# A change to a kernel

A Trainium2 kernel in raw Bass. Each change is traced through the code before it is run; then its result is given, and at the end why.

## The inputs

The reference program's inputs, by name, type and shape:

~~~text
x: float32 [64, 64, 1024]
itok_B_4_50: int32 [64]
itok_B_0_15: int32 [64]
L0_cond_A: float32 [64, 1024, 16]
L0_cond_B: float32 [64, 16, 1024]
L0_cond2_weights: float32 [16, 64, 64]
L0_ffn_W_base: float32 [1024, 1024]
L0_ffn_b_base: float32 [1024]
L0_ffn_W_router: float32 [8, 1024]
L0_ffn_A_stack: float32 [8, 16, 1024]
L0_ffn_B_stack: float32 [8, 1024, 16]
~~~

## The kernel

This version passes the check below. Parts that the changes do not touch are left out, as marked.

~~~python
from contextlib import ExitStack
import concourse.bass as bass
import numpy as np
from concourse import mybir
F32 = mybir.dt.float32
F32R = mybir.dt.float32r
I32 = mybir.dt.int32
U32 = mybir.dt.uint32
ALU = mybir.AluOpType
ACT = mybir.ActivationFunctionType
P = 128
NS, C, L = 64, 64, 1024
R = 16
E = 8
NT = NS * C // P
SPT = P // C
GS = P // R
NG = NS // GS
TPG = NT // NG
KC = L // P
Q = L // 4
H = L // 2
TR = SPT * R
STK = 3 * TR
HW = E * R + E
NCE = Q + 2
LAG = 2
U = 4
RB = 3
NSEL = 5
LORA_SCALE = 2.0
TALL = P + 1 + E
SMALL = TALL + P + STK
DCOLS = 2 * NCE + 6 * Q + NCE
KCOLS = 5 * Q
def constants():
    def cos(n):
        return np.cos(2 * np.pi * (n % L) / L)
    def sin(n):
        s = np.sin(2 * np.pi * (n % L) / L)
# ... lines 41 to 44 left out
    l = np.arange(Q)[:, None]
    ce = np.zeros((Q, NCE))
    ce[:, :Q] = cos(l * even)
    ce[:, Q] = cos(l[:, 0] * Q)
    se = sin(l * even)
    se[:, P] = sin(l[:, 0] * Q)
# ... lines 51 to 53 left out
    so[0] = sin(Q * odd)
    mid = np.zeros((P, NCE))
    mid[0, :Q] = np.rint(cos(Q * even))
    mid[0, Q] = 1.0
    def chunks(m):
        return [m[:P], m[P:]]
    dft = np.concatenate([*chunks(ce), *chunks(se), *chunks(co), *chunks(so), mid], axis=1)
    c = np.arange(Q)
    wt = np.full((P, 1), 2.0 / L)
    w0 = wt.copy()
    w0[0] = 1.0 / L
    fe, fo = 2 * i[:, None], 2 * i[:, None] + 1
    d_odd, d_even = 2 * c + 1, 2 * c + 2
    q = np.zeros((P, Q))
    q[0] = 2.0 / L * np.rint(cos(Q * d_even))
    back = np.concatenate([w0 * cos(fe * d_even), wt * cos(fo * d_even),
                           w0 * cos(fe * d_odd), wt * cos(fo * d_odd), q], axis=1)
    small = np.zeros((P, SMALL))
    small[:, :P] = np.eye(P)
    small[:, P] = np.arange(P) * 2 * L + 1
    small[:, P + 1:TALL] = np.arange(E)
    small[:TR, TALL:TALL + P] = (np.arange(TR)[:, None] // R) == (np.arange(P)[None, :] // C)
    small[:TR, TALL + P:] = np.tile(np.eye(TR), 3)
    return {"dft": dft.astype(np.float32), "back": back.astype(np.float32),
            "small": small.astype(np.float32)}
def build(nc, x, attn_ids, mix_ids, ad_a, ad_b, mix_w, w_base, b_base, w_router, a_stack, b_stack,
          dft, back, small, out):
    with ExitStack() as ctx:
        def sb(name, shape, dt=F32):
            return ctx.enter_context(nc.sbuf_tensor(name, shape, dt))
        y2_d = [nc.dram_tensor(f"y2_d{u}", (P * 2 * L, 1), F32, kind="Internal").ap() for u in range(U)]
        const = sb("const", [P, SMALL])
        ident = const[:, 0:P]
        rowbase = const[:, P:P + 1]
        iota8 = const[:, P + 1:TALL]
        mask = const[0:TR, TALL:TALL + P]
        repeat = const[0:TR, TALL + P:SMALL]
        ids = const[TR:TR + 1, TALL:TALL + 2 * NS].bitcast(I32)
        wt_hi = sb("wt_hi", [P, KC, L], F32R)
        wt_lo = sb("wt_lo", [P, KC, L], F32R)
        aw = sb("aw", [P, KC, HW])
        bs_hi = sb("bs_hi", [P, L], F32R)
        bs_lo = sb("bs_lo", [P, L], F32R)
        back_hi = sb("back_hi", [P, 5, Q], F32R)
        back_lo = sb("back_lo", [P, 4, Q], F32R)
        bias = sb("bias", [P, L])
        dft_m = sb("dft_m", [P, DCOLS])
        tiles(nc, locals())
def wait_apart(eng, regs, holds, *waits):
    if all(isinstance(value, int) for _, value in waits):
        regs = []
    else:
        for reg, (_, value) in zip(regs, waits):
            eng.reg_mov(reg, value)
        eng.wait_ge(*holds)
    for n, (sem, value) in enumerate(waits):
        eng.wait_ge(sem, regs[n] if regs else value)
def tiles(nc, v):
    x, out, y2_d = v["x"], v["out"], v["y2_d"]
    ident, mask, repeat, rowbase, iota8 = v["ident"], v["mask"], v["repeat"], v["rowbase"], v["iota8"]
    ids, bias, dft_m = v["ids"], v["bias"], v["dft_m"]
    wt_hi, wt_lo, aw = v["wt_hi"], v["wt_lo"], v["aw"]
    bs_hi, bs_lo, back_hi, back_lo = v["bs_hi"], v["bs_lo"], v["back_hi"], v["back_lo"]
    with ExitStack() as ctx:
# ... lines 118 to 123 left out
        row = [sb(f"row{u}", [P, L]) for u in range(U)]
        adapter = [sb(f"adapter{k}", [STK, 2 * L], F32R) for k in range(2)]
        mix = [sb(f"mix{u}", [P, P]) for u in range(U)]
        turn = sb("turn", [P, L])
        xt = turn[:, :].rearrange("p (k c) -> p k c", k=KC)
        x2 = turn[:, :].rearrange("p (k r) -> p k r", k=KC)
        sq = turn[:, :].rearrange("p (a b h r) -> p a b h r", a=2, b=2, h=2)
        pw = [turn[:, a * 2 * 2 * P:a * 2 * 2 * P + 2 * P] for a in range(2)]
        s_t = sb("s_t", [STK, P], F32R)
        eo = sb("eo", [P, 5, P])
        bx = eo[0:TR, 0, :]
# ... lines 135 to 137 left out
        y = sb("y", [P, L])
        corr0 = [sb(f"corr0_{k}", [P, 1]) for k in range(2)]
        rolled = [sb(f"rolled{n}", [P, L]) for n in range(RB)]
# ... lines 141 to 162 left out
        comb = sb("comb", [P, 2, E])
        combine = sb("combine", [P, E])
        ht_hi = sb("ht_hi", [P, P], F32R)
        ht_lo = sb("ht_lo", [P, P], F32R)
        x2_hi = sb("x2_hi", [P, KC, P], F32R)
        x2_lo = sb("x2_lo", [P, KC, P], F32R)
        r1 = sb("r1", [P, L])
        a_raw = r1[:, :].rearrange("p (s j r) -> p s j r", s=GS, j=KC)
        at = r1
        r2 = sb("r2", [P, 2 * (H + 1)])
        a_perm = r2[:, 0:L].rearrange("p (j c) -> p j c", j=KC)
        fold1 = r2[:, :].rearrange("p (a l) -> p a l", a=2)
        r3 = sb("r3", [P, L])
        fold2 = r3[:, :].rearrange("p (a l) -> p a l", a=4)
        b_raw = r3
        ft = sb("ft", [P, KC, P])
        bt = sb("bt", [P, KC, P])
        g_hi = sb("g_hi", [P, 2, L], F32R)
        g_lo = sb("g_lo", [P, 2, L], F32R)
        t_ps, x_ps, o_ps = ps("t_ps", L), ps("x_ps", L), ps("o_ps", L)
        h_ps, c_ps = ps("h_ps", 512), ps("c_ps", 512)
        ht_ps = h_ps[:, 256:256 + P]
        bx_ps = c_ps[0:TR, P:2 * P]
        s_ps = c_ps[0:STK, 0:P]
        small_in = sem("small_in")
        ids_in = sem("ids_in")
        dft_in = sem("dft_in")
        back_in = sem("back_in")
        st_in = sem("st_in")
        bias_in = sem("bias_in")
        w_in = [sem(f"w_in{n}") for n in range(RB)]
# ... lines 194 to 199 left out
        rolled_in = [sem(f"rolled_in{n}") for n in range(RB)]
# ... lines 201 to 203 left out
        st_out = sem("st_out")
        bs_l = sem("bs_l")
        back_h = sem("back_h")
        back_l = sem("back_l")
        w_ps = sem("w_ps")
        w_h = sem("w_h")
        w_l = sem("w_l")
        a_side = sem("a_side")
        at_ps = sem("at_ps")
        at_out = sem("at_out")
# ... lines 214 to 221 left out
        bt_ps = sem("bt_ps")
        bt_out = sem("bt_out")
# ... lines 224 to 255 left out
        cleared = sem("cleared")
# ... lines 257 to 260 left out
        SUMS = NSEL + 1
        holds = (cleared, 1)
        a_st, r_st = row[3], row[1]
        b_st = row[2][:, :].rearrange("p (e j r) -> p e j r", e=E, j=KC)
        def slots(eng, slot):
            for s in range(U):
                slot(s, s % U, s // U)
            with eng.Fori(1, NG - 1) as i:
                for u in range(U):
                    slot(i * U + u, u, i)
            for s in range(NT - U, NT + LAG):
                slot(s, s % U, s // U)
        def has_attn(s):
            return not isinstance(s, int) or s < NT
        def has(t):
            return not isinstance(t, int) or 0 <= t < NT
        def from_first(t):
            return not isinstance(t, int) or t > 0
        def has_group(g):
            return not isinstance(g, int) or g < NG
        def before(u, i, n):
# ... lines 282 to 287 stand in the diff
            x_t = x.rearrange("(t b) c l -> t (b c) l", b=SPT)
# ... lines 289 to 295 stand in the diff
                for s in range(GS):
                    n = sample_id(g * GS + s, NS - 1)
                    if s == 0 and from_first(g):
# ... lines 299 to 310 stand in the diff
                    sp.wait_ge(out_saved[u], i * 16)
                elif t == 1:
                    sp.wait_ge(st_ps, 2)
                sp.dma_start(row[u][:, :], x_t[bass.ds(t, 1)].rearrange("o p l -> (o p) l")
                             ).then_inc(row_in[u], 16)
            def load_adapter(t, u, i):
                if u == 0:
                    wait_apart(sp, regs, holds, (g_h, 2 * i + 2), (g_lo_at, i + 1), (g_lo_sp, i + 1))
                if not isinstance(t, int) or t >= 2:
                    sp.wait_ge(y_mm, t - 1)
                k = u % 2
                for n, src in enumerate((g_hi, g_lo, g_hi)):
                    sp.dma_start(adapter[k][n * TR:(n + 1) * TR, :].bitcast(F32),
                                 src[u * TR:(u + 1) * TR, :, :].bitcast(F32).rearrange("p a l -> p (a l)")
                                 ).then_inc(adapter_in[k], 16)
            def load_mix(t, u):
                for b in range(SPT):
                    n = sample_id(t * SPT + b + NS, v["mix_w"].shape[0] - 1)
                    sp.dma_start(mix[u][b * C:(b + 1) * C, b * C:(b + 1) * C],
                                 v["mix_w"][bass.ds(n, 1)].rearrange("o c d -> (o c) d")
                                 ).then_inc(mix_in[u], 16)
            def slot(s, u, i):
                un, in_ = (u + 1) % U, i + (u + 1) // U
                if has_attn(s + 1):
                    load_adapter(s + 1, un, in_)
                    load_row(s + 1, un, in_)
                    load_mix(s + 1, un)
                if u == 3 and has_group(i + 2):
                    load_a(i + 2)
                if u == 1 and has_group(i + 1):
                    load_b(i + 1)
                if has_attn(s):
                    sp.wait_ge(y_out, s + 1)
                    y2 = y2_d[u].rearrange("(p l) o -> p (l o)", p=P)
                    for h in range(2):
                        sp.dma_start(y2[:, h * L:(h + 1) * L], y[:, :]).then_inc(y_saved, 16)
                t = s - LAG
                if has(t):
                    ut, it = before(u, i, LAG)
                    sp.wait_ge(out_add, t + 1)
                    sp.dma_start(out_t[bass.ds(t, 1)].rearrange("o p l -> (o p) l"), row[ut][:, :]
# ... lines 352 to 385 stand in the diff
        @blk.tensor
        def _(pe):
            def three(dst, pairs, start, stop):
                n, last = 0, None
                todo = [(a, b) for (ah, al), (bh, bl) in pairs for a, b in ((ah, bh), (ah, bl), (al, bh))]
                for a, b in todo:
                    last = pe.matmul(dst, a, b, start=start and n == 0, stop=stop and n == len(todo) - 1)
                    n += 1
                return last
            def transposed(dst, chunks):
                for n, src in enumerate(chunks):
                    last = pe.transpose(dst[:, n * P:(n + 1) * P], src, ident)
                return last
            def a_transposed(g):
                pe.wait_ge(a_side, g + 1)
# ... lines 401 to 407 stand in the diff
                if not odd:
                    pe.wait_ge(ft_out, g + 1)
                def mm(dst, c, at0, width, start=False, stop=False):
                    return pe.matmul(dst, ft[:, c, :], dft_m[:, at0:at0 + width], start=start, stop=stop,
                                     skip_group_check=True)
                ev, od = x_ps[:, 0:512], x_ps[:, 512:1024]
                sines = 2 * NCE
                if not odd:
                    mm(ev[:, 0:NCE], 0, 0, NCE, start=True)
                    mm(ev[:, 0:NCE], 1, NCE, NCE)
                    mm(ev[:, 0:NCE], 4, DCOLS - NCE, NCE)
                    mm(ev[:, Q:2 * Q], 4, sines, Q)
                    mm(ev[:, Q:2 * Q], 5, sines + Q, Q, stop=True)
                    return
                mm(od[:, 0:Q], 2, sines + 2 * Q, Q, start=True)
# ... lines 423 to 431 stand in the diff
                    if from_first(s):
                        pe.wait_ge(y_free, s)
                for c in range(4 * half, 4 * half + 4):
                    last = pe.transpose(t_ps[:, c * P:(c + 1) * P], row[u][:, c * P:(c + 1) * P], ident)
                last.then_inc(xt_ps, 1)
            def b_times_x(s, u, i):
                if u == 0:
                    pe.wait_ge(bt_out, i + 1)
                if from_first(s):
                    pe.wait_ge(top_step, TOPS * (s - 1) + 2)
                for c in range(KC):
                    if c % 4 == 0:
                        pe.wait_ge(xt_out, 2 * s + 1 + c // 4)
                    last = pe.matmul(bx_ps, bt[:, c, u * TR:(u + 1) * TR], xt[:, c, :],
                                     start=c == 0, stop=c == KC - 1)
                last.then_inc(bx_mm, 1)
            def bx_repeated(s):
                pe.wait_ge(bx_out, s + 1)
                pe.matmul(s_ps, repeat, bx, start=True, stop=True).then_inc(s_mm, 1)
            def spectrum(s, u, i):
# ... lines 452 to 454 left out
                for c in range(KC):
                    last = pe.matmul(t_ps[:, c * P:(c + 1) * P], adapter[u % 2][:, L + c * P:L + (c + 1) * P],
                                     s_t[:, :], start=True, stop=True)
                last.then_inc(spec_mm, 1)
            def adapter_out(s, u):
                pe.wait_ge(sq_out, s + 1)
                for h in range(2):
                    last = pe.matmul(t_ps[:, h * 512:(h + 1) * 512], s_t[:, :],
                                     adapter[u % 2][:, h * 512:(h + 1) * 512], start=True, stop=True)
                last.then_inc(y_mm, 1)
            def correlation(s):
# ... lines 466 to 469 left out
                three(c_ps[:, 0:Q], [pair(2), pair(3)], True, True)
                three(c_ps[:, Q:2 * Q], [pair(0), pair(1)], True, False)
                pe.matmul(c_ps[:, Q:2 * Q], eo_hi[:, 4, :], back_hi[:, 4, :], start=False, stop=False)
                pe.matmul(c_ps[:, Q:2 * Q], eo_lo[:, 4, :], back_hi[:, 4, :], start=False, stop=True
                          ).then_inc(corr_mm, 1)
            def mixed(t, u, i):
                pe.wait_ge(mix_in[u], (i + 1) * 32)
                pe.wait_ge(sum_step, SUMS * t + SUMS)
                for c in range(KC):
                    last = pe.matmul(x_ps[:, c * P:(c + 1) * P], row[u][:, c * P:(c + 1) * P], mix[u][:, :],
# ... lines 480 to 482 left out
            def project(t):
                if from_first(t):
                    pe.wait_ge(ht_l, t)
                for c in range(KC):
                    if c % 4 == 0:
                        pe.wait_ge(x2_f, 2 * t + 1 + c // 4)
                    last = pe.matmul(h_ps[:, 0:HW], x2[:, c, :], aw[:, c, :], start=c == 0, stop=c == KC - 1)
                last.then_inc(h_mm, 1)
            def h_transposed(t):
                pe.wait_ge(hc_out, t + 1)
                pe.transpose(ht_ps, hc, ident).then_inc(ht_mm, 1)
            def base(t, c):
                if c % 4 == 0:
                    pe.wait_ge(x2_l, 2 * t + 1 + c // 4)
                if c == 0 and from_first(t):
                    pe.wait_ge(out_add, t)
                for h in range(2):
                    cols = slice(h * 512, (h + 1) * 512)
                    three(o_ps[:, cols], [((x2_hi[:, c, :], x2_lo[:, c, :]),
                                           (wt_hi[:, c, cols], wt_lo[:, c, cols]))], c == 0, False)
            def experts(t):
                pe.wait_ge(ht_l, t + 1)
                for h in range(2):
                    cols = slice(h * 512, (h + 1) * 512)
# ... lines 507 to 515 stand in the diff
                    if ffn:
                        base(t, c)
                    if c < 2 and attn:
                        x_transposed(s, u, i, c)
                    if c == 2 and attn:
                        b_times_x(s, u, i)
                    if c == 2 and u in (0, 2) and prep and ffn:
# ... lines 523 to 528 stand in the diff
                        bx_repeated(s)
                    if c == 3 and u == 2 and prep:
                        a_spectrum(g, False)
                    if c == 4 and attn:
                        spectrum(s, u, i)
                    if c == 4 and u == 2 and prep:
                        a_spectrum(g, True)
                    if c == 4 and u == 3 and prep:
                        b_transposed(g)
                    if c == 6 and u == 1 and prep:
                        fold_transposed(g)
                    if c == 5 and attn:
                        adapter_out(s, u)
                if ffn:
                    experts(t)
                if has(s - 1):
                    if prep and u == 0:
                        pe.wait_ge(at_out, 2 * g + 2)
                    if prep and u == 1:
                        pe.wait_ge(ft_out, g + 1)
                    if prep and u == 2:
                        pe.wait_ge(g_h, 2 * g + 2)
                        pe.wait_ge(g_lo_sp, g + 1)
                    if prep and u == 3:
                        pe.wait_ge(bt_out, g + 1)
                    mixed(s - 1, *before(u, i, 1))
                if attn:
                    correlation(s)
            pe.wait_ge(small_in, 32)
            pe.wait_ge(st_in, 48)
            for k in range(KC):
                at0 = (k // 3) * 512 + (k % 3) * HW
                dst = t_ps[:, at0:at0 + HW] if k < 6 else c_ps[:, (k - 6) * HW:(k - 5) * HW]
                pe.transpose(dst[:, 0:P], a_st[:, k * P:(k + 1) * P], ident)
                last = pe.transpose(dst[:, P:HW], r_st[0:E, k * P:(k + 1) * P], ident[0:E, 0:E])
# ... lines 564 to 596 stand in the diff
            def copy(dst, src):
                return act.activation(dst, src, ACT.Copy)
            def flat(ap, rule):
                return ap.rearrange(rule)
            def side_by_side(src):
                return copy(a_perm.rearrange("p j (s r) -> p j s r", s=GS), src.rearrange("p s j r -> p j s r"))
            def a_beside(g):
                act.wait_ge(a_in, (g + 1) * 16 * GS)
                if from_first(g):
                    act.wait_ge(f2, 5 * g)
                else:
                    act.wait_ge(st_ps, 2)
                side_by_side(a_raw).then_inc(a_side, 1)
            def a_out(g):
                act.wait_ge(at_ps, g + 1)
                act.wait_ge(a_side, g + 1)
                for b in range(2):
                    copy(at[:, :].rearrange("q (p j) -> q j p", j=KC)[:, 4 * b:4 * b + 4, :],
                         x_ps[:, b * 512:(b + 1) * 512].rearrange("q (j p) -> q j p", j=4)).then_inc(at_out, 1)
            def fold_out(g):
                act.wait_ge(ft_ps, g + 1)
                copy(ft[:, :, :].rearrange("p k c -> p (k c)"), x_ps[:, :]).then_inc(ft_out, 1)
            def a_high(g, u, i):
                act.wait_ge(at_out, 2 * g + 2)
                if from_first(g):
                    act.wait_ge(adapter_in[(u + 1) % 2], adapter_loads(u + 1, i))
                copy(g_hi[:, 0, :], at[:, :]).then_inc(g_h, 1)
            def spectrum_high(g):
                act.wait_ge(sp_ps, g + 1)
                copy(g_hi[:, 1, :], x_ps[:, :]).then_inc(g_h, 1)
# ... lines 627 to 635 stand in the diff
                        act.wait_ge(w_step, 2 * last)
                    act.activation(ex[:, :], val[:, 0:NSEL + 1], ACT.Exp, bias=neg_max[:, :],
                                   accum_out=ex_sum[:, :]).then_inc(exp_out, 1)
                if has(t):
                    act.wait_ge(r_step, RS * t + 3)
                    act.activation(rex[:, :], rval[:, 0:2], ACT.Exp, bias=rneg[:, :],
                                   accum_out=rsum[:, :]).then_inc(rexp_out, 1)
                if attn:
                    for h in range(2):
                        act.wait_ge(xt_ps, 2 * s + 1 + h)
                        if h == 0 and has(t):
                            act.wait_ge(h_mm, t + 1)
                        elif h == 0 and isinstance(s, int) and s == 1:
# ... lines 649 to 654 stand in the diff
                    act.wait_ge(ht_mm, t + 1)
                    if from_first(t):
                        act.wait_ge(out_mm, t)
                    act.activation(ht_hi[:, :], ht_ps, ACT.Copy).then_inc(ht_h, 1)
                if attn:
                    act.wait_ge(s_mm, s + 1)
                    if from_first(s):
                        act.wait_ge(y_mm, s)
                    act.activation(s_t[:, :], s_ps, ACT.Copy).then_inc(s_hi, 1)
                if prep and u == 2:
                    a_high(g, u, i)
# ... lines 666 to 671 stand in the diff
                    b_out(g)
                if attn:
                    act.wait_ge(y_mm, s + 1)
                    if from_first(s):
                        act.wait_ge(sum_step, SUMS * (s - 1) + 1)
                        act.wait_ge(y_saved, 32 * s)
                    act.activation(y[:, :], t_ps[:, :], ACT.Copy).then_inc(y_out, 1)
                    act.wait_ge(y_out, s + 1)
                    act.activation(t_ps[:, :], y[:, :], ACT.Square, accum_out=corr0[u % 2][:, :]).then_inc(y_free, 1)
                    act.wait_ge(fold_step, FS * s + FS)
                    if from_first(s):
                        act.wait_ge(corr_mm, s)
                        act.wait_ge(eo_l, s)
                    act.activation(eo_hi[:, :, :].rearrange("p a r -> p (a r)"),
                                   eo[:, :, :].rearrange("p a r -> p (a r)"), ACT.Copy).then_inc(eo_h, 1)
                if prep and u == 1:
                    fold_out(g)
                if has(last):
                    for h in range(2):
                        act.wait_ge(x2_mm, 2 * last + 1 + h)
                        act.activation(x2[:, 4 * h:4 * h + 4, :].rearrange("p k r -> p (k r)"),
                                       x_ps[:, h * 512:(h + 1) * 512], ACT.Copy).then_inc(x2_f, 1)
                        act.activation(x2_hi[:, 4 * h:4 * h + 4, :].rearrange("p k r -> p (k r)"),
# ... lines 695 to 704 stand in the diff
            copy(aw[:, 0:3, :], t_ps[:, 0:3 * HW].rearrange("p (k c) -> p k c", k=3))
            copy(aw[:, 3:6, :], t_ps[:, 512:512 + 3 * HW].rearrange("p (k c) -> p k c", k=3)).then_inc(st_out, 1)
            copy(aw[:, 6:8, :], c_ps[:, 0:2 * HW].rearrange("p (k c) -> p k c", k=2)).then_inc(st_out, 1)
            act.wait_ge(st_ps, 2)
            copy(bs_hi[:, :].rearrange("q (p j) -> q j p", j=KC),
                 o_ps[:, :].rearrange("q (j p) -> q j p", j=KC)).then_inc(st_out, 1)
            a_beside(0)
# ... lines 712 to 731 stand in the diff
            regs = [dve.alloc_register(f"dve_wait{n}") for n in range(2)]
            def low(dst, src, hi):
                return dve.tensor_tensor(dst, src, hi.bitcast(F32), ALU.subtract)
            def top_delays(s, k):
                n = [TOPS * s]
                def step(ins, wait=True):
                    ins.then_inc(top_step, 1)
                    n[0] = n[0] + 1
                    if wait:
                        dve.wait_ge(top_step, n[0])
                corr = c_ps[:, :]
                wait_apart(dve, regs, holds, (corr_mm, s + 1), *([(exp_out, s)] if from_first(s) else []))
                step(dve.max(val[:, :], corr), False)
                wait_apart(dve, regs, holds, (top_step, n[0]))
                step(dve.max_index(idx[:, :], val[:, :], corr))
                step(dve.tensor_scalar(in_even[:, :], idx[:, 0:3], float(Q), 1.0 - H, ALU.is_ge, ALU.mult))
                step(dve.scalar_tensor_tensor(delay[:, 0:3], idx[:, 0:3], 2.0, in_even[:, :], ALU.mult, ALU.add))
                step(dve.tensor_scalar(is_mid[:, :], idx[:, 0:2], float(H - 1), None, ALU.is_equal), False)
                step(dve.tensor_scalar(not_mid[:, :], idx[:, 0:2], float(H - 1), None, ALU.not_equal), False)
                step(dve.tensor_scalar(mirror[:, :], delay[:, 0:3], -1.0, float(L - 2), ALU.mult, ALU.add))
                step(dve.tensor_tensor(part[:, :], mirror[:, 0:2], not_mid[:, :], ALU.mult))
# ... lines 753 to 761 left out
            def weights(s):
# ... lines 763 to 765 left out
                if from_first(s):
# ... lines 767 to 769 left out
            def add_y(s, u):
                dve.scalar_tensor_tensor(row[u][:, :], y[:, :], weight[:, 5:6], row[u][:, :],
                                         ALU.mult, ALU.add).then_inc(sum_step, 1)
            def add_rolled(s, u, n):
                a_tile = (NSEL - 1 - n % RB) // RB + 1
                dve.wait_ge(rolled_in[n % RB], 16 * (a_tile * s + n // RB + 1))
                dve.wait_ge(sum_step, SUMS * s + n + 1)
                dve.scalar_tensor_tensor(row[u][:, :], rolled[n % RB][:, :], weight[:, n:n + 1], row[u][:, :],
                                         ALU.mult, ALU.add).then_inc(sum_step, 1)
            def router(t):
# ... lines 780 to 785 left out
                wait_apart(dve, regs, holds, (h_mm, t + 1), *([(hc_out, t)] if from_first(t) else []))
                step(dve.max(rval[:, :], h_ps[:, P:HW]), False)
                wait_apart(dve, regs, holds, (r_step, n[0]))
                step(dve.max_index(ridx[:, :], rval[:, :], h_ps[:, P:HW]), False)
                step(dve.tensor_scalar(rneg[:, :], rval[:, 0:1], -1.0, None, ALU.mult), True)
                step(dve.tensor_copy(ridx_f[:, :], ridx[:, 0:2]), False)
                dve.wait_ge(rexp_out, t + 1)
                step(dve.reciprocal(rinv[:, :], rsum[:, :]))
                step(dve.tensor_scalar(rp[:, :], rex[:, :], rinv[:, :], LORA_SCALE, ALU.mult, ALU.mult))
                step(dve.tensor_scalar(comb[:, 0, :], iota8, ridx_f[:, 0:1], rp[:, 0:1], ALU.is_equal, ALU.mult),
                     False)
                step(dve.tensor_scalar(comb[:, 1, :], iota8, ridx_f[:, 1:2], rp[:, 1:2], ALU.is_equal, ALU.mult))
                step(dve.tensor_tensor(combine[:, :], comb[:, 0, :], comb[:, 1, :], ALU.add))
                dve.tensor_tensor(hc.rearrange("p (e r) -> p e r", e=E),
                                  h_ps[:, 0:P].rearrange("p (e r) -> p e r", e=E),
                                  combine[:, :].unsqueeze(2).broadcast_to([P, E, R]), ALU.mult
                                  ).then_inc(hc_out, 1)
            def bx_masked(s):
                dve.wait_ge(bx_mm, s + 1)
                dve.tensor_tensor(bx, bx_ps, mask, ALU.mult).then_inc(bx_out, 1)
            def stack_low(s):
                dve.wait_ge(s_hi, s + 1)
                low(s_t[2 * TR:STK, :], s_ps[2 * TR:STK, :], s_t[2 * TR:STK, :]).then_inc(s_lo, 1)
# ... lines 809 to 817 stand in the diff
                    router(t)
                if has(last):
                    weights(last)
# ... lines 821 to 826 stand in the diff
                    dve.wait_ge(ht_h, t + 1)
# ... lines 828 to 833 stand in the diff
                            spectrum_low(g)
                        add_rolled(last, ul, n)
                if has_attn(s):
                    dve.wait_ge(eo_h, s + 1)
                    low(eo_lo[:, :, :].rearrange("p a r -> p (a r)"), eo[:, :, :].rearrange("p a r -> p (a r)"),
                        eo_hi[:, :, :].rearrange("p a r -> p (a r)")).then_inc(eo_l, 1)
                if has(t):
                    ut = (u - LAG) % U
                    dve.wait_ge(out_mm, t + 1)
                    dve.wait_ge(biased, t + 1)
                    dve.tensor_tensor(row[ut][:, :], o_ps[:, :], row[ut][:, :], ALU.add).then_inc(out_add, 1)
                if has(last):
                    for h in range(2):
                        dve.wait_ge(x2_h, 2 * last + 1 + h)
# ... lines 848 to 871 stand in the diff
            regs = [pool.alloc_register(f"pool_wait{n}") for n in range(3)]
            for u in range(U):
                pool.memset(mix[u][:, :], 0.0)
            pool.memset(eo[:, 4, :], 0.0).then_inc(cleared, 1)
            def folds(g):
                pool.wait_ge(at_out, 2 * g + 2)
                fwd, rev = at[:, 1:H], at[:, L - 1:H:-1]
                pool.tensor_tensor(fold1[:, 0, 1:H], fwd, rev, ALU.add).then_inc(f1, 1)
                pool.tensor_tensor(fold1[:, 1, 1:H], fwd, rev, ALU.subtract).then_inc(f1, 1)
                pool.tensor_copy(fold1[:, 0, 0:H + 1:H], at[:, 0:H + 1:H]).then_inc(f1, 1)
                wait_apart(pool, regs, holds, (f1, 3 * g + 3), *([(bt_ps, g)] if from_first(g) else []))
                s, d = fold1[:, 0, :], fold1[:, 1, :]
                pool.tensor_tensor(fold2[:, 0, :], s[:, 0:Q], s[:, H:Q:-1], ALU.add).then_inc(f2, 1)
                pool.tensor_tensor(fold2[:, 1, :], s[:, 0:Q], s[:, H:Q:-1], ALU.subtract).then_inc(f2, 1)
                pool.tensor_tensor(fold2[:, 2, 1:Q], d[:, 1:Q], d[:, H - 1:Q:-1], ALU.subtract).then_inc(f2, 1)
                pool.tensor_tensor(fold2[:, 3, 1:Q], d[:, 1:Q], d[:, H - 1:Q:-1], ALU.add).then_inc(f2, 1)
                pool.tensor_copy(fold2[:, 2:4, 0:1], fold1[:, :, Q:Q + 1]).then_inc(f2, 1)
            def a_low(g):
                pool.wait_ge(g_h, 2 * g + 1)
                pool.tensor_tensor(g_lo[:, 0, :], at[:, :], g_hi[:, 0, :].bitcast(F32), ALU.subtract
                                   ).then_inc(g_lo_at, 1)
            def bias_added(t, u):
                pool.wait_ge(x2_mm, 2 * t + 2)
                pool.tensor_tensor(row[u][:, :], row[u][:, :], bias[:, :], ALU.add).then_inc(biased, 1)
            def gather(s, u):
                wait_apart(pool, regs, holds, (top_step, TOPS * s + 10), (y_saved, 32 * (s + 1)),
                           *([(sum_step, SUMS * s)] if from_first(s) else []))
                for n in range(NSEL):
                    if n >= RB:
                        wait_apart(pool, regs, holds, (sum_step, SUMS * s + n - RB + 2))
                    pool.indirect_dma_start(out=rolled[n % RB][:, :], out_offset=None, in_=y2_d[u],
                                            in_offset=bass.IndirectOffsetOnAxis(ap=off[:, n:n + 1], axis=0)
                                            ).then_inc(rolled_in[n % RB], 16)
            def powers(s):
# ... lines 906 to 912 left out
                if from_first(s):
# ... lines 914 to 921 left out
                both = turn[:, :].rearrange("p (a b c) -> p a b c", a=2, b=2)[:, :, 0, :]
# ... lines 923 to 938 left out
            pool.wait_ge(bias_in, 16)
# ... lines 940 to 942 left out
def kernel(**inputs):
# ... lines 944 to 950 left out
    args.append(nc.dram_tensor("out", (NS, C, L), F32, kind="ExternalOutput").ap())
    build(nc, *args)
    return run(nc, [arrays], core_ids=[0]).results[0]["out"]
~~~

## The check

Each version is built for the chip and then run in the instruction-level simulator with its race detector on. The run must end, and the outputs must be finite and agree with the reference within bounds. A version can fail by a data race, a semaphore race, a deadlock, NaN or inf, wrong values, a read of memory that it has not written, or a refusal by the build. The simulator fills memory that was never written with NaN and refuses most reads of bytes that still belong to an earlier tile. The race detector takes semaphore waits and drains, with what follows from them, as order. Queue order serves between TensorE's matmuls and transposes, except in the row-tile case below; on another engine it does not order a compute instruction's write after an earlier compute instruction's read, whatever the distance. It also counts as data races, when nothing orders them, two engines on one PSUM bank and 32-partition quadrant, reads included; two matmuls from different row tiles of one tiling mode into one bank and quadrant; and two Pool instructions in which different Q7 cores both read or both write the same 16 partitions, the cores being counted from each operand's start partition. A wait on an engine's compute instruction covers its earlier compute instructions. Most reads of SBUF or PSUM bytes last written under another tensor's name are refused, padding included.

## Change 1, to the kernel above

~~~diff
--- before.py
+++ after.py
@@ -282,6 +282,13 @@
             return ((u - n) % U, i + (u - n) // U)
         def adapter_loads(u, i):
             return (i * (U // 2) + u // 2 + 1) * 48
+        def load_w(eng, m):
+            if m >= RB:
+                eng.wait_ge(w_ps, m - RB + 1)
+            eng.dma_start(rolled[m % RB][:, :], v["w_base"].rearrange("(m p) i -> m p i", p=P)[m]
+                          ).then_inc(w_in[m % RB], 16)
+        def w_at(m):
+            return t_ps if m in (0, 2, 4) else o_ps
         @blk.sync
         def _(sp):
             regs = [sp.alloc_register(f"sp_wait{n}") for n in range(3)]
@@ -289,7 +296,6 @@
             out_t = out.rearrange("(t b) c l -> t (b c) l", b=SPT)
             a_src = v["ad_a"].rearrange("n (p j) r -> n p (j r)", p=P)
             a_dst = r1[:, :].rearrange("p (s f) -> p s f", s=GS)
-            w_src = v["w_base"].rearrange("(m p) i -> m p i", p=P)
             def sample_id(n, most):
                 return sp.value_load(ids[0:1, bass.ds(n, 1)], min_val=0, max_val=most)
             def load_a(g):
@@ -299,12 +305,12 @@
                         wait_apart(sp, regs, holds, (g_h, 2 * g), (g_lo_at, g), (f1, 3 * g))
                     sp.dma_start(a_dst[:, s, :], a_src[bass.ds(n, 1)].rearrange("o p f -> (o p) f")
                                  ).then_inc(a_in, 16)
-            def load_b(g):
+            def load_b(g, dst=b_raw):
                 for s in range(GS):
                     n = sample_id(g * GS + s, NS - 1)
-                    if s == 0:
+                    if s == 0 and from_first(g):
                         sp.wait_ge(ft_ps, g + 1)
-                    sp.dma_start(b_raw[s * R:(s + 1) * R, :],
+                    sp.dma_start(dst[s * R:(s + 1) * R, :],
                                  v["ad_b"][bass.ds(n, 1)].rearrange("o r l -> (o r) l")).then_inc(b_in, 16)
             def load_row(t, u, i):
                 if not isinstance(t, int) or t >= U:
@@ -352,34 +358,19 @@
                                  ).then_inc(out_saved[ut], 16)
             sp.dma_start(ids[0:1, 0:NS], v["attn_ids"].rearrange("(o n) -> o n", o=1)).then_inc(ids_in, 16)
             sp.dma_start(ids[0:1, NS:2 * NS], v["mix_ids"].rearrange("(o n) -> o n", o=1)).then_inc(ids_in, 16)
-            sp.dma_start(v["const"][:, 0:TALL], v["small"][:, 0:TALL]).then_inc(small_in, 16)
-            sp.dma_start(v["const"][0:TR, TALL:SMALL], v["small"][0:TR, TALL:SMALL]).then_inc(small_in, 16)
-            sp.dma_start(row[2][:, :].rearrange("p (e f) -> p e f", e=E),
-                         v["b_stack"].rearrange("e (p j) r -> p e (j r)", p=P)).then_inc(st_in, 16)
-            sp.dma_start(a_st[:, :], v["a_stack"].rearrange("e r d -> (e r) d")).then_inc(st_in, 16)
-            sp.dma_start(r_st[0:E, :], v["w_router"]).then_inc(st_in, 16)
             sp.wait_ge(ids_in, 32)
             load_a(0)
-            def load_w(m):
-                if m >= RB:
-                    sp.wait_ge(w_ps, m - RB + 1)
-                sp.dma_start(rolled[m % RB][:, :], w_src[m]).then_inc(w_in[m % RB], 16)
-            for m in range(RB):
-                load_w(m)
-            sp.dma_start(dft_m[:, :], v["dft"]).then_inc(dft_in, 16)
-            load_w(RB)
-            sp.dma_start(y[:, :], v["back"][:, 0:4 * Q]).then_inc(back_in, 16)
-            sp.dma_start(turn[:, 0:Q], v["back"][:, 4 * Q:5 * Q]).then_inc(back_in, 16)
-            for m in range(RB + 1, KC):
-                load_w(m)
-            load_b(0)
+            load_b(0, row[0])
+            for m in range(RB, KC - 2):
+                load_w(sp, m)
+            sp.wait_ge(cleared, 1)
+            load_mix(0, 0)
+            sp.wait_ge(bt_ps, 1)
+            load_row(0, 0, 0)
+            for m in range(KC - 2, KC):
+                load_w(sp, m)
+            load_adapter(0, 0, 0)
             load_a(1)
-            sp.dma_start(bias[:, :], v["b_base"].rearrange("(o n) -> o n", o=1).broadcast_to([P, L])
-                         ).then_inc(bias_in, 16)
-            sp.wait_ge(cleared, 1)
-            load_row(0, 0, 0)
-            load_adapter(0, 0, 0)
-            load_mix(0, 0)
             slots(sp, slot)
             for u in range(U):
                 sp.wait_ge(out_saved[u], 16 * NT // U)
@@ -401,7 +392,8 @@
                 transposed(x_ps, [a_perm[:, j, :] for j in range(KC)]).then_inc(at_ps, 1)
             def fold_transposed(g):
                 pe.wait_ge(f2, 5 * g + 5)
-                pe.wait_ge(at_out, 2 * g + 2)
+                if not from_first(g):
+                    pe.wait_ge(bt_out, 1)
                 transposed(x_ps, [fold2[:, j // 2, (j % 2) * P:(j % 2 + 1) * P] for j in range(KC)]
                            ).then_inc(ft_ps, 1)
             def a_spectrum(g, odd):
@@ -423,9 +415,9 @@
                 mm(od[:, 0:Q], 3, sines + 3 * Q, Q)
                 mm(od[:, Q:2 * Q], 6, sines + 4 * Q, Q)
                 mm(od[:, Q:2 * Q], 7, sines + 5 * Q, Q, stop=True).then_inc(sp_ps, 1)
-            def b_transposed(g):
+            def b_transposed(g, src=b_raw):
                 pe.wait_ge(b_in, (g + 1) * 16 * GS)
-                transposed(x_ps, [b_raw[:, j * P:(j + 1) * P] for j in range(KC)]).then_inc(bt_ps, 1)
+                transposed(x_ps, [src[:, j * P:(j + 1) * P] for j in range(KC)]).then_inc(bt_ps, 1)
             def x_transposed(s, u, i, half):
                 if half == 0:
                     pe.wait_ge(row_in[u], (i + 1) * 16)
@@ -507,9 +499,17 @@
                     last = three(o_ps[:, cols], [((ht_hi[:, :], ht_lo[:, :]), (bs_hi[:, cols], bs_lo[:, cols]))],
                                  False, True)
                 last.then_inc(out_mm, 1)
+            def w_transposed(m):
+                pe.wait_ge(w_in[m % RB], 16 * (m // RB + 1))
+                if m < 2:
+                    pe.wait_ge(*((st_out, 1), (bs_l, 1))[m])
+                else:
+                    pe.wait_ge(w_l, m - 1 if m < KC - 2 else m)
+                transposed(w_at(m), [rolled[m % RB][:, j * P:(j + 1) * P] for j in range(KC)]).then_inc(w_ps, 1)
             def slot(s, u, i):
                 t, g = s - LAG, i + 1
                 attn, ffn, prep = has_attn(s), has(t), has_group(g)
+                first = isinstance(s, int) and s == 0
                 if ffn:
                     project(t)
                 for c in range(KC):
@@ -523,6 +523,8 @@
                         pe.wait_ge(x2_l, 2 * t + 2)
                     if c == 2 and u == 0 and prep:
                         a_transposed(g)
+                    if first and c in (2, 4):
+                        w_transposed(KC - 2 + (c - 2) // 2)
                     if c == 3 and ffn:
                         h_transposed(t)
                     if c == 3 and attn:
@@ -564,33 +566,22 @@
             last.then_inc(st_ps, 1)
             pe.wait_ge(bst_side, 1)
             transposed(o_ps, [a_perm[:, j, :] for j in range(KC)]).then_inc(st_ps, 1)
-            def w_transposed(m):
-                pe.wait_ge(w_in[m % RB], 16 * (m // RB + 1))
-                if m < 2:
-                    pe.wait_ge(*((st_out, 1), (bs_l, 1))[m])
-                else:
-                    pe.wait_ge(w_l, m - 1)
-                transposed((t_ps, o_ps)[m % 2], [rolled[m % RB][:, j * P:(j + 1) * P] for j in range(KC)]
-                           ).then_inc(w_ps, 1)
             w_transposed(0)
             a_transposed(0)
             w_transposed(1)
             w_transposed(2)
+            pe.wait_ge(at_out, 2)
+            b_transposed(0, row[0])
+            w_transposed(3)
             fold_transposed(0)
-            w_transposed(3)
             pe.wait_ge(dft_in, 16)
             a_spectrum(0, False)
             a_spectrum(0, True)
             w_transposed(4)
             w_transposed(5)
+            pe.wait_ge(w_l, 5)
             pe.wait_ge(g_h, 2)
             pe.wait_ge(g_lo_sp, 1)
-            b_transposed(0)
-            w_transposed(6)
-            w_transposed(7)
-            pe.wait_ge(w_l, KC)
-            pe.wait_ge(st_out, 2)
-            pe.wait_ge(back_l, 1)
             slots(pe, slot)
         @blk.scalar
         def _(act):
@@ -627,9 +618,14 @@
             def b_out(g):
                 act.wait_ge(bt_ps, g + 1)
                 copy(bt[:, :, :].rearrange("p k c -> p (k c)"), x_ps[:, :]).then_inc(bt_out, 1)
+            def w_high(m):
+                act.wait_ge(w_ps, m + 1)
+                copy(wt_hi[:, :, m * P:(m + 1) * P],
+                     w_at(m)[:, :].rearrange("p (k o) -> p k o", k=KC)).then_inc(w_h, 1)
             def slot(s, u, i):
                 t, last, g = s - LAG, s - 1, i + 1
                 attn, prep = has_attn(s), has_group(g)
+                first = isinstance(s, int) and s == 0
                 if has(last):
                     act.wait_ge(top_step, TOPS * last + TOPS)
                     if from_first(last):
@@ -649,6 +645,9 @@
                             act.wait_ge(fold_step, FS)
                         act.activation(xt[:, 4 * h:4 * h + 4, :].rearrange("p k c -> p (k c)"),
                                        t_ps[:, h * 512:(h + 1) * 512], ACT.Copy).then_inc(xt_out, 1)
+                if first:
+                    w_high(KC - 2)
+                    a_beside(1)
                 if prep and u == 0:
                     a_out(g)
                 if has(t):
@@ -666,6 +665,8 @@
                 if attn:
                     act.wait_ge(spec_mm, s + 1)
                     act.activation(turn[:, :], t_ps[:, :], ACT.Square).then_inc(sq_out, 1)
+                if first:
+                    w_high(KC - 1)
                 if prep and u == 2:
                     spectrum_high(g)
                 if prep and u == 3:
@@ -695,10 +696,19 @@
                                        x_ps[:, h * 512:(h + 1) * 512], ACT.Copy).then_inc(x2_h, 1)
                 if u == 3 and has_group(g + 1):
                     a_beside(g + 1)
-            def w_high(m):
-                act.wait_ge(w_ps, m + 1)
-                copy(wt_hi[:, :, m * P:(m + 1) * P],
-                     (t_ps, o_ps)[m % 2][:, :].rearrange("p (k o) -> p k o", k=KC)).then_inc(w_h, 1)
+            act.dma_start(v["const"][:, 0:TALL], v["small"][:, 0:TALL]).then_inc(small_in, 16)
+            act.dma_start(row[2][:, :].rearrange("p (e f) -> p e f", e=E),
+                          v["b_stack"].rearrange("e (p j) r -> p e (j r)", p=P)).then_inc(st_in, 16)
+            act.dma_start(a_st[:, :], v["a_stack"].rearrange("e r d -> (e r) d")).then_inc(st_in, 16)
+            act.dma_start(r_st[0:E, :], v["w_router"]).then_inc(st_in, 16)
+            act.dma_start(v["const"][0:TR, TALL:SMALL], v["small"][0:TR, TALL:SMALL]).then_inc(small_in, 16)
+            for m in range(RB):
+                load_w(act, m)
+            act.dma_start(dft_m[:, :], v["dft"]).then_inc(dft_in, 16)
+            act.dma_start(y[:, :], v["back"][:, 0:4 * Q]).then_inc(back_in, 16)
+            act.dma_start(turn[:, 0:Q], v["back"][:, 4 * Q:5 * Q]).then_inc(back_in, 16)
+            act.dma_start(bias[:, :], v["b_base"].rearrange("(o n) -> o n", o=1).broadcast_to([P, L])
+                          ).then_inc(bias_in, 16)
             act.wait_ge(st_in, 48)
             side_by_side(b_st).then_inc(bst_side, 1)
             act.wait_ge(st_ps, 1)
@@ -712,20 +722,17 @@
             w_high(0)
             a_out(0)
             w_high(1)
+            w_high(2)
+            b_out(0)
+            w_high(3)
+            fold_out(0)
+            a_high(0, 3, -1)
             act.wait_ge(back_in, 32)
             copy(back_hi[:, 0:4, :].rearrange("p a c -> p (a c)"), y[:, :]).then_inc(back_h, 1)
             copy(back_hi[:, 4, :], turn[:, 0:Q]).then_inc(back_h, 1)
-            w_high(2)
-            fold_out(0)
-            w_high(3)
-            a_high(0, 3, -1)
             spectrum_high(0)
             w_high(4)
             w_high(5)
-            b_out(0)
-            w_high(6)
-            w_high(7)
-            a_beside(1)
             slots(act, slot)
         @blk.vector
         def _(dve):
@@ -809,9 +816,15 @@
             def spectrum_low(g):
                 dve.wait_ge(g_h, 2 * g + 2)
                 low(g_lo[:, 1, :], x_ps[:, :], g_hi[:, 1, :]).then_inc(g_lo_sp, 1)
+            def w_low(m):
+                dve.wait_ge(w_h, m + 1)
+                low(wt_lo[:, :, m * P:(m + 1) * P],
+                    w_at(m)[:, :].rearrange("p (k o) -> p k o", k=KC),
+                    wt_hi[:, :, m * P:(m + 1) * P]).then_inc(w_l, 1)
             def slot(s, u, i):
                 t, last, g = s - LAG, s - 1, i + 1
                 ul = (u - 1) % U
+                first = isinstance(s, int) and s == 0
                 if has(last):
                     top_delays(last, ul % 2)
                 if has(t):
@@ -821,6 +834,8 @@
                     add_y(last, ul)
                 if has_attn(s):
                     bx_masked(s)
+                if first:
+                    w_low(KC - 2)
                 if has(last):
                     add_rolled(last, ul, 0)
                 if has(t):
@@ -828,6 +843,8 @@
                     low(ht_lo[:, :], ht_ps, ht_hi[:, :]).then_inc(ht_l, 1)
                 if has_attn(s):
                     stack_low(s)
+                if first:
+                    w_low(KC - 1)
                 if has(last):
                     for n in range(1, NSEL):
                         if n == 2 and u == 2 and has_group(g):
@@ -848,24 +865,17 @@
                         low(x2_lo[:, 4 * h:4 * h + 4, :].rearrange("p k r -> p (k r)"),
                             x_ps[:, h * 512:(h + 1) * 512],
                             x2_hi[:, 4 * h:4 * h + 4, :].rearrange("p k r -> p (k r)")).then_inc(x2_l, 1)
-            def w_low(m):
-                dve.wait_ge(w_h, m + 1)
-                low(wt_lo[:, :, m * P:(m + 1) * P],
-                    (t_ps, o_ps)[m % 2][:, :].rearrange("p (k o) -> p k o", k=KC),
-                    wt_hi[:, :, m * P:(m + 1) * P]).then_inc(w_l, 1)
             dve.wait_ge(st_out, 3)
             low(bs_lo[:, :].rearrange("q (p j) -> q j p", j=KC), o_ps[:, :].rearrange("q (j p) -> q j p", j=KC),
                 bs_hi[:, :].rearrange("q (p j) -> q j p", j=KC)).then_inc(bs_l, 1)
-            w_low(0)
-            w_low(1)
+            for m in range(4):
+                w_low(m)
             dve.wait_ge(back_h, 1)
             low(back_lo[:, :, :].rearrange("p a c -> p (a c)"), y[:, :],
                 back_hi[:, 0:4, :].rearrange("p a c -> p (a c)")).then_inc(back_l, 1)
-            w_low(2)
-            w_low(3)
             spectrum_low(0)
-            for m in range(4, KC):
-                w_low(m)
+            w_low(4)
+            w_low(5)
             slots(dve, slot)
         @blk.gpsimd
         def _(pool):
~~~

### Trace

1. The diff, hunk by hunk.
- Shared helpers: `load_w(eng, m)` (rolled, w_ps, w_in) and `w_at(m)`. `w_at` gives t_ps for m = 0, 2, 4 and o_ps for 1, 3, 5, 6, 7.
- SP: `w_src` goes. `load_b(g, dst)` drops the ft_ps wait at g = 0. The prologue puts B in row[0], loads W tiles 3..7, and moves mix, row and adapter loads.
- PE helpers: `fold_transposed(0)` waits bt_out 1 in place of at_out 2, and `b_transposed` takes a source.
- PE slot: with `first`, `w_transposed(6)` comes at c = 2 and `w_transposed(7)` at c = 4.
- PE prologue: reordered; the waits w_l 8, st_out 2 and back_l 1 go, and w_l 5 is added.
- ACT: `w_high(6)`, `a_beside(1)` and `w_high(7)` move into slot 0. Input DMAs are issued from ACT. The prologue is reordered, and its closing `a_beside(1)` goes.
- DVE: `w_low(6)` and `w_low(7)` move into slot 0; the prologue is reordered.

2. W loads. ACT issues m = 0..2 and SP m = 3..7. SP waits w_ps m-2: m = 3 waits 1, m = 5 waits 3, m = 6 waits 4, m = 7 waits 5. Tile 6 reuses rolled[0], last read by transpose 3, the fourth increment. Tile 7 reuses rolled[1], last read by transpose 4, the fifth. Each w_in[k] rises 16, 32, 48, and each later load starts after its predecessor was consumed. The counts match.

3. row[0] holds B in the prologue. GS*R = 128 rows of L fit [P, L]. `b_transposed(0, row[0])` waits b_in 128, and SP waits `bt_ps, 1` before `load_row(0, 0, 0)`. That wait closes the reuse. fold2 shares r3 with b_raw, but group 0's B no longer lies there, so the dropped ft_ps wait guards nothing at g = 0.

4. x_ps in the prologue. PE order: A transpose, B after `pe.wait_ge(at_out, 2)`, fold after bt_out 1, spectrum after ft_out 1. ACT order: w_high(0), a_out, w_high(1), w_high(2), b_out, w_high(3), fold_out, a_high, back, spectrum_high, w_high(4), w_high(5). PE produces in the same sequence: w0, a, w1, w2, b, w3, fold, spectrum, w4, w5. No cycle appears here.

5. t_ps and o_ps in the prologue.
- Transposes 2..5 wait w_l 1, 2, 3, 4. Each target tensor was last read two tiles earlier, by the low that the wait counts.
- Transpose 0 waits st_out 1, after both t_ps copies. Transpose 1 waits bs_l 1.
- `pe.wait_ge(w_l, 5)` frees t_ps of tile 4 before slot 0. Tile 6 waits w_l 6, after low(5) read o_ps.

6. The removed waits.
- back_l precedes `w_low(4)` on DVE, so w_l 5 covers it.
- st_out 2 concerns c_ps and aw. `b_times_x` waits xt_out, whose ACT instructions follow those copies, so the wait covers them.
- at_out 2 in `fold_transposed(0)` was already taken by PE before `b_transposed`.

7. Is the turn buffer overwritten early? ACT reads `turn[:, 0:Q]` for back_hi before spectrum_high. PE passes g_lo_sp 1 before `x_transposed`, DVE's spectrum_low having waited g_h 2. ACT's xt write waits xt_ps, so the chain returns to ACT and closes the hazard.

8. DMAs from ACT into const: the second writes partitions 0..31 from column TALL, while ids sit at partition 32. These are disjoint. PE waits small_in 32 for both.

9. Slot 0 on PE, with s = 0, u = 0, i = 0: t = -2, ffn false, g = 1, and prep true since NG = 8.
- At c = 0 and 1, the two x transposes.
- At c = 2, `b_times_x`; then the condition `if c == 2 and u == 0 and prep:` runs `a_transposed(1)`; after it `if first and c in (2, 4):` runs `w_transposed(6)`.
- `a_transposed(1)` opens with `pe.wait_ge(a_side, g + 1)`, that is a_side >= 2.

10. Who raises a_side to 2? `a_beside(0)` in the ACT prologue gives 1. The second increment comes from `a_beside(1)`. The old prologue call to it, just before `slots(act, slot)`, is deleted. The new call stands in slot 0:
`w_high(KC - 2)` and then `a_beside(1)`.
The other call, `if u == 3 and has_group(g + 1)`, first comes in slot 3 with group 2.

11. What does ACT's `w_high(6)` need? `act.wait_ge(w_ps, m + 1)` is w_ps >= 7. Before the slots PE ran tiles 0..5, so w_ps is 6. The seventh increment belongs to `w_transposed(6)`, which PE has queued behind `a_transposed(1)`. So PE waits a_side 2 from ACT, and ACT waits w_ps 7 from PE.

12. Can anything break the cycle? The waits stand in each engine's own in-order stream; the Trainium skill describes PE pulling only LDWEIGHTS forward, with matmuls remaining in program order. A transpose is a matmul, so tile 6 cannot overtake. No printed line elsewhere increments w_ps or a_side. The cycle does not depend on timing.

13. Do both engines reach those points? ACT's xt copies wait xt_ps 1 and 2, which PE posts at c = 0 and 1. `b_times_x` waits xt_out 2 and bt_out 1, both available. In slot 0 top_step is skipped, since `from_first(0)` is false. SP's row, adapter and mix loads need cleared 1, bt_ps 1, w_ps 5, g_h 2, g_lo_at 1 and g_lo_sp 1, all met in the prologue. `load_a(1)` needs f1 3, g_h 2 and g_lo_at 1, also met.

14. The rest, briefly. DVE's `w_low(6)` after `bx_masked(0)` would wait w_h 7, so DVE stops as well. Tile 7 at c = 4 is never reached. The new operands read one PSUM tensor and one SBUF tensor on DVE and are legal, like the prologue lows.

15. Weighing. The prologue's new accesses close by the waits in steps 2 to 8, and no race shown there is met earlier. The certain fault is the PE/ACT cycle of steps 9 to 11 in slot 0: `a_transposed(1)` stands before `w_transposed(6)` on PE, while `w_high(6)` stands before `a_beside(1)` on ACT. The forecast is a deadlock.

Verdict before the run: it deadlocks (chance of passing: 3 in 100).

### Result

The version deadlocked.

~~~text
DeadlockException: Deadlock detected!
simulate(): machine quiescent with 43 timeline(s) still parked — deadlock:
  core 0 I-1720: parked on SemWait { wait: SyncWait { sync_type: semaphore, id: 138, ant_name: Some("a_side"), wait_mode: sem_ge_imm, wait_value: Some(2), wait_reg: None }, receive_overhead_ns: 29 }
  core 0 I-3590: parked on SemWait { wait: SyncWait { sync_type: semaphore, id: 135, ant_name: Some("w_ps"), wait_mode: sem_ge_imm, wait_value: Some(7), wait_reg: None }, receive_overhead_ns: 8 }
  core 0 I-4186: parked on SemWait { wait: SyncWait { sync_type: semaphore, id: 136, ant_name: Some("w_h"), wait_mode: sem_ge_imm, wait_value: Some(7), wait_reg: None }, receive_overhead_ns: 7 }
[cut]
~~~

## Trying a fix

Steps 9 to 11 found this fault. I-1720 parked on `a_side` 2 is PE in `a_transposed(1)`; I-3590 on `w_ps` 7 is ACT in `w_high(6)`; I-4186 on `w_h` 7 is DVE in `w_low(6)`. The message is cut. ACT must call `a_beside(1)` first.

~~~diff
--- before.py
+++ after.py
@@ -647,6 +647,6 @@
                                        t_ps[:, h * 512:(h + 1) * 512], ACT.Copy).then_inc(xt_out, 1)
                 if first:
+                    a_beside(1)
                     w_high(KC - 2)
-                    a_beside(1)
                 if prep and u == 0:
                     a_out(g)
~~~

`a_beside(1)` needs only `a_in` 256 and `f2` 5, which SP and Pool supply without slot 0 of ACT. It then raises `a_side` to 2, PE posts `w_ps` 7, and `w_high(6)` and `w_low(6)` follow. Tile 7 waits `w_l` 7 before `spectrum`, and ACT reaches `w_high(7)` afterwards, so no like cycle shows. No count or space changes. The risk is a race in slot 0 that the deadlock hid, or one in left-out lines. Chance of passing: 86 in 100.

The patched version passed the check.

The run confirms that swapping the two calls on ACT removes the crossed waits and that the check finds no race or deadlock behind them; the patched version was not run on a chip. The patch cures the fault and keeps the whole change. It gives up only the order in which `w_high(6)` came before `a_beside(1)` on ACT. The code shows another place, on PE: `w_transposed(6)` ahead of `a_transposed(1)`, untested.

## Why change 1 failed

Each engine's stream keeps order, and here two waits cross; that rests on the code. The Trainium skill's TensorE page lets only LDWEIGHTS be pulled ahead, and its hang page names unsatisfiable semaphore waits, so a chip would hang too (not run). Before the change `a_beside(1)` ran in the ACT prologue, and tiles 6 and 7 were transposed before the slots.

The trace in hindsight. Steps 9 to 11 decided it, and the message bears them out, as it does step 14 on DVE. One count is false: step 2 says "Each w_in[k] rises 16, 32, 48". Tiles 2 and 5 alone use w_in[2], since KC is 8 and RB is 3, so it stops at 32; the waits still match. Step 12's statement on other increments covers printed lines only. The pass of the patched version shows that the prologue reordering in steps 2 to 8 satisfies the check; it settles nothing about the chip.

To carry over. When work moves from a prologue into a slot on several engines, list for each engine the order of its waits and increments in that slot, and look for a cycle of waits, over two engines or more, in which each wait stands ahead of the increment that the next one needs.
